# A change to a kernel

A Trainium2 kernel in raw Bass. Each change is traced through the code before it is run; then its result is given, and at the end why.

## The inputs

From the reference program:

~~~python
kernel_name = 'mk_conv_preact_d4_conv_nchw16_r4_77368a'
~~~

The reference program's inputs, by name, type and shape:

~~~text
x: float32 [8, 16, 128, 128]
L0_conv_w_experts: float32 [3, 16, 16, 3, 3]
L0_conv_bias: float32 [16]
L0_conv_fc_w: float32 [3, 16]
L0_conv_fc_b: float32 [3]
L1_conv_weight: float32 [16, 1, 3, 3]
L3_conv_w1: float32 [64, 128]
L3_conv_w2: float32 [64, 64]
L3_conv_w3: float32 [64, 64]
L3_conv_w4: float32 [64, 64]
L3_conv_w5: float32 [64, 64]
~~~

## The kernel

This version passes the check below. Parts that the changes do not touch are left out, as marked.

~~~python
from contextlib import ExitStack
import numpy as np
import concourse.bass as bass
from concourse import mybir
F32 = mybir.dt.float32
F32R = mybir.dt.float32r
ALU = mybir.AluOpType
ACT = mybir.ActivationFunctionType
AX = mybir.AxisListType
B, C, H, W = 8, 16, 128, 128
R = 8
K = H // R
P = R * C
N = K * W
Q = 4
KB = K // Q
CH = KB * W
EXPERTS = 3
HID = 64
M = P // 32
# ... lines 21 to 24 left out
WIN = 2 * R * C // 4
ORDER = (0, 2, 1, 3)
LAYERS = 4
# ... lines 28 to 48 left out
        at, cols = 0, []
# ... lines 50 to 57 left out
def build(nc, x, w_experts, conv_bias, fc_w, fc_b, w_depth, w1, w2, w3, w4, w5, con_early, con_channel, con_late, out):
    with ExitStack() as ctx:
# ... lines 60 to 63 left out
        def sem(name):
            return ctx.enter_context(nc.semaphore(name))
        def const(name, rows=None):
# ... lines 67 to 70 left out
        y1 = sb("y1", [P, K, W + 2])
# ... lines 72 to 119 left out
        pz = pb("pz", [P, M, CH])
        pc = pb("pc", [P, 2, CH])
        po = pb("po", [P, CH])
# ... lines 123 to 135 left out
        y0_written = sem("y0_written")
        y1_written = sem("y1_written")
# ... lines 138 to 151 left out
        conv_evac = [sem(f"conv_evac{k}") for k in range(3)]
        route_step = sem("route_step")
        logits_mm = sem("logits_mm")
        route_exp = sem("route_exp")
        mix_step = sem("mix_step")
        spread_step = sem("spread_step")
# ... lines 158 to 164 stand in the diff
        out_evac = sem("out_evac")
        out_stored = sem("out_stored")
        xv = x.rearrange("b c (k r) w -> b r c k w", r=R)
        ov = out.rearrange("b c (k r) w -> b r c k w", r=R)
        def sample(i, j=None):
            if j is None:
                return xs[:, bass.ds(i * N, N)]
            return xs[:, bass.ds(i * N + j * CH, CH)]
        def blocks(t, j):
            return t[:, j * KB:(j + 1) * KB, :]
# ... lines 175 to 182 left out
        SPREAD = 5
        WIN0 = 14 * 16
        WIN1 = 12 * 16
# ... lines 186 to 215 stand in the diff
            return not isinstance(i, int) or 0 <= i < B
        def part_before(t, p):
            if p:
                return t - 1, p - 1
            return None if isinstance(t, int) and t == 1 else (t - 2, Q - 1)
        def rounds(eng, one):
# ... lines 222 to 226 left out
        def spread(eng, i):
            eng.wait_ge(mix_step, i * MIX + MIX)
            if not (isinstance(i, int) and i == 0):
                eng.wait_ge(conv_mm[0], 2 * i)
# ... lines 231 to 238 left out
            eng.wait_ge(spread_step, i * SPREAD + 2)
            eng.tensor_tensor(t0[:, :, :], t0[:, :, :], tpart[:, 0, :, :], ALU.add).then_inc(spread_step, 1)
            eng.wait_ge(spread_step, i * SPREAD + 4)
            eng.tensor_tensor(t0[:, :, :], t0[:, :, :], tpart[:, 1, :, :], ALU.add).then_inc(spread_step, 1)
        def around(y, win, h, last):
            a, b = h * WIN, WIN - h * WIN
            lo, hi = h * K // 2, (h + 1) * K // 2
            first, end = max(lo, 1), min(hi, K - 1)
# ... lines 247 to 253 left out
        def windows0(eng, i, halves, last):
            for h in halves:
                eng.wait_ge(y0_written, Y0 * i + Y0 // 2 * (h + 1))
                for dst, rows in around(y0, win0, h, False):
                    eng.dma_start(dst, rows).then_inc(win0_in, 16)
                dst, rows = ((win0[1][3 * C:4 * C, K - 1:K], y0[6 * C:7 * C, K - 1:K]) if h else
                             (win0[0][0:C, 0:1], y0[C:2 * C, 0:1]))
                eng.dma_start(dst, rows).then_inc(win0_in, 16)
            if last:
                eng.wait_ge(y0_written, Y0 * i + Y0)
                for h in range(2):
                    for dst, rows in around(y0, win0, h, True):
# ... lines 266 to 276 stand in the diff
        def stacks(eng, i, h):
            eng.wait_ge(near_rows, Q * i + 2 * h + 2)
            if not (isinstance(i, int) and i == 0):
                eng.nop(nofuse=True)
                eng.wait_ge(z_mm, zn(i - 1, 2 * h + 1, 0, M - 1))
                eng.nop(nofuse=True)
            lo, hi = h * K // 2, (h + 1) * K // 2
            up, down = max(lo, 1), max(lo - 1, 0)
            for m in range(M):
                a, b = max(2 * m - 1, 0), min(2 * m + 3, R)
                top, bottom = C * (a - 2 * m + 1), C * (b - 2 * m)
                eng.dma_start(stack[m][top:3 * C, lo:hi], near_sum[C * a:C * (2 * m + 2), lo:hi]).then_inc(stack_in[h], 16)
                eng.dma_start(stack[m][3 * C:5 * C, lo:hi], y3[2 * C * m:2 * C * m + 2 * C, lo:hi, 1:W + 1]).then_inc(stack_in[h], 16)
                eng.dma_start(stack[m][5 * C:5 * C + bottom, lo:hi], near_sum[2 * C * m:C * b, lo:hi]).then_inc(stack_in[h], 16)
            eng.dma_start(stack[0][0:C, up:hi], near_sum[7 * C:P, up - 1:hi - 1]).then_inc(stack_in[h], 16)
            eng.dma_start(stack[3][7 * C:P, down:hi - 1], near_sum[0:C, down + 1:hi]).then_inc(stack_in[h], 16)
        block = ctx.enter_context(nc.Block())
        @block.sync
        def _(sp):
            def load(i):
                sp.dma_start(xs[:, bass.ds(i * N, N)].rearrange("p (k w) -> p k w", w=W), xv[i]).then_inc(x_loaded, 16)
            def load_rows(i, first, end):
                sp.dma_start(xs[first * C:end * C, i * N:(i + 1) * N].rearrange("p (k w) -> p k w", w=W),
                             xv[i][first:end]).then_inc(x_loaded, 16)
            load(0)
            sp.dma_start(tables[0], con_early).then_inc(s_early, 16)
            def store(j):
                sp.wait_ge(out_evac, Q * j + Q)
                sp.dma_start(ov[j] if isinstance(j, int) else ov[bass.ds(j, 1)].rearrange("b r c k w -> (b r) c k w"),
                             xs[:, bass.ds(j * N, N)].rearrange("p (k w) -> p k w", w=W)).then_inc(out_stored, 16)
            def one(t):
# ... lines 308 to 313 left out
                first = isinstance(t, int) and t == 1
# ... lines 315 to 351 left out
            sp.wait_ge(out_stored, B * LOAD)
        @block.gpsimd
        def _(pool):
# ... lines 355 to 357 left out
            pool.memset(win1[1][:, K - 1, :], 0.0).then_inc(zeroed, 1)
            for at in (0, W + 1):
                pool.memset(y1[:, :, at:at + 1], 0.0).then_inc(zeroed, 1)
            pool.memset(y2[:, :], 0.0).then_inc(zeroed, 1)
            pool.memset(box_sum[:, 0, :], 0.0).then_inc(zeroed, 1)
            pool.memset(box_sum[:, K + 1, :], 0.0).then_inc(zeroed, 1)
            pool.memset(stack[0][:, 0, :], 0.0).then_inc(zeroed, 1)
            pool.memset(stack[3][:, K - 1, :], 0.0).then_inc(zeroed, 1)
            pool.wait_ge(zeroed, N_ZEROED)
            pool.wait_ge(s_early, 16)
            def scales(i, k):
                pool.wait_ge(stat_step[k], i * STAT + Q + 3)
                pool.tensor_tensor(nv[k][:, 0:1], gs[k][:, 0:1], gs[k][:, 0:1], ALU.mult).then_inc(stat_step[k], 1)
                pool.wait_ge(stat_step[k], i * STAT + Q + 4)
                pool.nop(nofuse=True)
# ... lines 373 to 379 stand in the diff
                pool.tensor_scalar(st[k][:, 1:2], gs[k][:, 0:1], st[k][:, 0:1], -1.0, ALU.mult, ALU.mult).then_inc(norm_step[k], 1)
            def pool_features(i):
                pool.wait_ge(norm_step[0], i * NORM + NORM)
                if isinstance(i, int) and i == 0:
                    pool.wait_ge(s_channel, 16 * N_CHANNEL_DMA)
                else:
                    pool.wait_ge(route_step, i * ROUTE)
                pool.nop(nofuse=True)
                pool.tensor_scalar(pooled[:, :], gs[0][0:C, 2:3], st[0][0:C, 0:1], st[0][0:C, 1:2], ALU.mult, ALU.add).then_inc(route_step, 1)
                pool.wait_ge(route_step, i * ROUTE + 1)
                pool.nop(nofuse=True)
                pool.tensor_scalar(fcp[:, :], fcT[:, :], pooled[:, 0:1], None, ALU.mult).then_inc(route_step, 1)
            def mix(i):
# ... lines 393 to 397 left out
                for e in range(1, EXPERTS):
# ... lines 399 to 403 left out
                    pool.tensor_tensor(wmix[:, 0, :], wmix[:, 0, :], wmix[:, 1, :], ALU.add).then_inc(mix_step, 1)
            def normal2(i, c):
# ... lines 406 to 408 left out
                rows = rows2(c)
                one, two = (st[2][:, n:n + 1].unsqueeze(2).to_broadcast([P, KB, W]) for n in range(2))
                pool.tensor_tensor(rows, sample(i, c).rearrange("p (k w) -> p k w", w=W), one, ALU.mult).then_inc(y2_scaled, 1)
                pool.wait_ge(y2_scaled, Q * i + c + 1 - Q)
                pool.tensor_tensor(rows, rows, two, ALU.add).then_inc(y2_written, 1)
            def normal0(i, c):
# ... lines 415 to 417 left out
                rows = blocks(y0, c)[:, :, 1:W + 1]
                one, two = (st[0][:, n:n + 1].unsqueeze(2).to_broadcast([P, KB, W]) for n in range(2))
                pool.tensor_tensor(rows, sample(i, c).rearrange("p (k w) -> p k w", w=W), one, ALU.mult).then_inc(y0_scaled, 1)
                pool.wait_ge(y0_scaled, Q * i + c + 1 - 3 * Q)
                pool.tensor_tensor(rows, rows, two, ALU.add).then_inc(y0_written, 1)
                if c % 2:
                    half = slice((c - 1) * KB, (c + 1) * KB)
                    pool.wait_ge(y0_written, Y0 * i + 2 * c)
                    pool.nop(nofuse=True)
                    pool.tensor_copy(y0[:, half, 0:1], y0[:, half, 2:3]).then_inc(y0_written, 1)
                    pool.tensor_copy(y0[:, half, W + 1:W + 2], y0[:, half, W - 1:W]).then_inc(y0_written, 1)
# ... lines 429 to 433 left out
            def near_sums(i, c):
# ... lines 435 to 439 left out
                y, o = blocks(y3, c), blocks(near_sum, c)
                pool.tensor_tensor(o, y[:, :, 0:W], y[:, :, 1:W + 1], ALU.add).then_inc(near_pairs_done, 1)
                pool.wait_ge(near_pairs_done, Q * i + c - 1)
                if isinstance(i, int) and i == 0 and c == 2:
# ... lines 444 to 449 stand in the diff
                    pool.wait_ge(box_rows, Q * t + Q)
                    for c in range(Q):
                        normal0(t + 2, c)
                    mix(t + 2)
                    spread(pool, t + 2)
                if has(t):
                    edges3(t)
# ... lines 457 to 465 stand in the diff
                        normal2(t + 1, c)
            scales(0, 0)
            pool_features(0)
            mix(0)
            spread(pool, 0)
            scales(0, 1)
# ... lines 472 to 476 left out
            pool_features(2)
            scales(0, 2)
            scales(1, 1)
            edges3(0)
            scales(0, 3)
            for c in range(2, Q):
# ... lines 483 to 490 stand in the diff
            rounds(pool, one)
        @block.scalar
        def _(act):
# ... lines 494 to 507 left out
            def normal0(i, c):
# ... lines 509 to 512 left out
                act.activation(blocks(y0, c)[:, :, 1:W + 1], sample(i, c).rearrange("p (k w) -> p k w", w=W), ACT.Identity,
                               bias=st[0][:, 1:2], scale=st[0][:, 0:1]).then_inc(y0_written, 1)
                if c % 2:
                    rows = slice((c - 1) * KB, (c + 1) * KB)
# ... lines 517 to 576 stand in the diff
                normal0(1, c)
            act.wait_ge(conv_mm[0], 2)
            windows0(act, 1, (1,), False)
# ... lines 580 to 587 stand in the diff
            rounds(act, one)
        @block.tensor
        def _(pe):
            def group_sums(i, k, freed=None):
                pe.wait_ge(stat_step[k], i * STAT + Q + 2)
                if freed:
                    pe.wait_ge(stat_step[freed[1]], freed[0] * STAT + Q + 3)
                last = pe.matmul(psm[:, 16 * k:16 * k + 2], const("group"), ms[k][:, :], start=True, stop=True)
                if k == 0:
                    last = pe.matmul(psm[:, 2:3], const("chan"), ms[k][:, 0:1], start=True, stop=True)
                last.then_inc(sums_mm[k], 1)
            def logits(i, freed=None):
                pe.wait_ge(route_step, i * ROUTE + 2)
                if freed:
                    pe.wait_ge(stat_step[freed[1]], freed[0] * STAT + Q + 3)
                pe.matmul(psm[:, 8:8 + EXPERTS], const("ones", C), fcp[:, :], start=True, stop=True).then_inc(logits_mm, 1)
            def box_band(i, c, d):
# ... lines 605 to 612 stand in the diff
                        pe.wait_ge(conv_evac[1], Q * i + Q)
                    if isinstance(i, int) and i == 0 and c == 0:
                        pe.wait_ge(matrices, 1)
                    pe.wait_ge(box_rows, Q * i + c + 1)
                if d == 2 and c < Q - 1:
                    pe.wait_ge(box_rows, Q * i + c + 2)
                mm = pe.matmul(chunk_bank(i, c), box_mat[:, d, :], box_sum[:, c * KB + d:(c + 1) * KB + d, RAD:RAD + W],
                               start=d == 0, stop=d == 2)
                if d == 2:
                    mm.then_inc(conv_mm[2], 1)
            def conv_taps(i, k, n, taps):
                if taps[0] == 0:
                    own = isinstance(i, int) and (i == 0 or (i, k) == (1, 0))
                    if own and i + k:
                        pe.wait_ge(conv_evac[1 - k], 2 * n + 2)
                    if n:
                        if not own:
                            pe.wait_ge(conv_evac[k], Q * i + 2)
                    elif k == 1:
# ... lines 632 to 638 stand in the diff
                            pe.wait_ge(conv_evac[1], Q * i)
                        pe.wait_ge(spread_step, SPREAD * i + SPREAD)
                        pe.wait_ge(win0_in, WIN0 * i + WIN0)
                    pe.nop(nofuse=True)
                mat, win = (t1, win1) if k else (t0, win0)
                for kw in taps:
                    for m in range(4):
                        for h in range(2):
                            rows = slice((m + h) % 2 * WIN, (m + h) % 2 * WIN + WIN)
                            last = pe.matmul(pair_banks(i, k, n)[2 * C * m:2 * C * m + 2 * C, h, :], mat[rows, kw, :],
# ... lines 649 to 657 stand in the diff
                        elif not (isinstance(j, int) and j == 0):
                            pe.wait_ge(g_written, zn(j - 1, Q - 1, LAYERS - 1, m))
                        if isinstance(j, int) and j == 0 and q == 0 and m % 2 == 0:
                            pe.wait_ge(conv_evac[2 - m], (2, 2 * Q)[m // 2])
                        if m == 0 and q < 2:
                            pe.wait_ge(stack_in[q], STACK * j + STACK)
                    else:
                        pe.wait_ge(g_written, zn(j, q, l - 1, m))
                    pe.nop(nofuse=True)
                    for rows, to in ((top, bottom), (bottom, top)) if m % 2 else ((top, top), (bottom, bottom)):
                        src = g[rows, m, :] if l else blocks(stack[m], q)[rows]
                        last = pe.matmul(pz[to, m, :], wT[rows, l, rows], src, start=True, stop=True)
# ... lines 670 to 737 stand in the diff
                          start=True, stop=True)
                pe.matmul(pc[:, 0, 500:509], const("spread", C), wd_in[:, :], start=True, stop=True)
                pe.matmul(pc[:, 0, 510:511], const("spread", C), bias_in[:, :], start=True, stop=True)
                pe.matmul(pc[:, 0, 440:440 + EXPERTS], const("ones", 1), fcb_in[:, :], start=True, stop=True).then_inc(setup_pe, 1)
# ... lines 742 to 762 left out
            conv_taps(1, 0, 0, range(3))
            conv_taps(1, 0, 1, range(3))
            for c in range(Q):
                for d in range(3):
                    box_band(0, c, d)
# ... lines 768 to 774 stand in the diff
            rounds(pe, one)
            last_layer(B - 1, Q - 1)
        @block.vector
        def _(dve):
            def setup_natural():
                dve.wait_ge(s_weights, 16 * N_WEIGHT_DMA)
                dve.wait_ge(zeroed, 2)
                dve.tensor_reduce(w1eff[:, :], w1raw[:, :].rearrange("p (c e) -> p c e", e=8), AX.X, ALU.add).then_inc(setup_dve, 1)
                dve.wait_ge(setup_dve, 2)
                for p in range(2):
                    half = slice(p * HID, (p + 1) * HID)
# ... lines 786 to 789 left out
            def setup_channels():
# ... lines 791 to 794 left out
                dve.tensor_copy(fcb[:, :], pc[:, 0, 440:440 + EXPERTS]).then_inc(setup_dve, 1)
            def setup_transposed():
                dve.wait_ge(setup_pe, 2)
                dve.tensor_copy(wT[:, :, :].rearrange("p m n -> p (m n)"), pz[:, 0, :]).then_inc(setup_dve, 1)
# ... lines 799 to 802 left out
            def setup_depthwise():
                dve.wait_ge(s_late, 16)
                for kh in range(3):
                    for kw in range(3):
                        if kh:
                            dve.wait_ge(setup_dve, 4 + 3 * kh + kw)
# ... lines 809 to 812 left out
            def chunk_stats(i, k, c):
                if k == 0:
                    if c == 0:
                        dve.wait_ge(x_loaded, loaded(i))
                else:
                    dve.wait_ge(conv_evac[k - 1], Q * i + (ORDER.index(c) if k < 3 else c) + 1)
                dve.nop(nofuse=True)
                dve.bn_stats(bn[k][:, c, :], sample(i, c)).then_inc(stat_step[k], 1)
            def merge_stats(i, k):
                dve.wait_ge(stat_step[k], i * STAT + Q)
                dve.nop(nofuse=True)
                dve.bn_aggr(ms[k][:, :], bn[k][:, :, :].rearrange("p q s -> p (q s)")).then_inc(stat_step[k], 1)
                dve.wait_ge(stat_step[k], i * STAT + Q + 1)
                dve.scalar_tensor_tensor(out=ms[k][:, 1:2], in0=ms[k][:, 0:1], scalar=ms[k][:, 0:1], in1=ms[k][:, 1:2],
                                         op0=ALU.mult, op1=ALU.add).then_inc(stat_step[k], 1)
            def group_var(i, k):
                n = 3 if k == 0 else 2
                dve.wait_ge(sums_mm[k], i + 1)
                dve.tensor_copy(gs[k][:, 0:n], psm[:, 16 * k:16 * k + n]).then_inc(stat_step[k], 1)
            def softmax_in(i):
                dve.wait_ge(logits_mm, i + 1)
                if isinstance(i, int) and i == 0:
                    dve.wait_ge(setup_dve, 1)
                dve.tensor_tensor(logit[:, :], psm[:, 8:8 + EXPERTS], fcb[:, :], ALU.add).then_inc(route_step, 1)
                dve.wait_ge(route_step, i * ROUTE + 3)
                dve.tensor_reduce(nmax[:, :], logit[:, :], AX.X, ALU.max, negate=True).then_inc(route_step, 1)
            def route_out(i):
                dve.wait_ge(route_exp, i + 1)
                dve.reciprocal(nmax[:, :], ex[:, EXPERTS:EXPERTS + 1]).then_inc(route_step, 1)
                dve.wait_ge(route_step, i * ROUTE + 5)
                dve.tensor_scalar(route[:, :], ex[:, 0:EXPERTS], nmax[:, 0:1], None, ALU.mult).then_inc(route_step, 1)
            def evacuate(i, k, c):
                if k < 2:
                    dve.wait_ge(conv_mm[k], 2 * i + c % 2 + 1)
                    o = pair_banks(i, k, c % 2)[:, c // 2, :]
                else:
                    dve.wait_ge(conv_mm[k], Q * i + c + 1)
                    o = chunk_bank(i, c)
                if k == 0:
                    ins = dve.scalar_tensor_tensor(out=sample(i, c), in0=o, scalar=bias0[:, 0:1], in1=sample(i, c),
                                                   op0=ALU.add, op1=ALU.add)
                elif k == 1:
                    ins = dve.tensor_tensor(sample(i, c), o, sample(i, c), ALU.add)
                else:
# ... lines 857 to 885 stand in the diff
            def box_scan(i, c):
                if c == 0:
                    if not (isinstance(i, int) and i == 0):
                        dve.wait_ge(conv_mm[2], Q * i)
                        for h in range(2):
                            dve.wait_ge(stack_in[h], STACK * i)
                dve.wait_ge(y2_written, Q * i + c + 1)
                n = KB * PITCH
                dve.tensor_tensor_scan(own_rows(box_sum, c).rearrange("p k w -> p (k w)"), y2[:, c * n + BOX:(c + 1) * n + BOX],
                                       y2[:, c * n:(c + 1) * n], 0.0, ALU.add, ALU.subtract).then_inc(box_rows, 1)
            def normal3(i, h):
                if h == 0:
                    dve.wait_ge(norm_step[3], i * NORM + NORM)
                rows = slice(h * K // 2, (h + 1) * K // 2)
                dve.tensor_scalar(y3[:, rows, 1:W + 1], sample(i).rearrange("p (k w) -> p k w", w=W)[:, rows, :], st[3][:, 0:1],
                                  st[3][:, 1:2], ALU.mult, ALU.add).then_inc(y3_written, 1)
            def normal2_first():
                dve.wait_ge(norm_step[2], NORM)
                dve.wait_ge(zeroed, N_ZEROED)
                for c in range(Q):
                    dve.tensor_scalar(rows2(c), sample(0, c).rearrange("p (k w) -> p k w", w=W), st[2][:, 0:1], st[2][:, 1:2],
                                      ALU.mult, ALU.add).then_inc(y2_written, 1)
            def near_first():
                normal3(0, 0)
                normal3(0, 1)
                dve.wait_ge(y3_edges, 2)
                dve.wait_ge(y3_written, 2)
                for c in range(2):
                    y, o = blocks(y3, c), blocks(near_sum, c)
# ... lines 915 to 1006 stand in the diff
            def stats_of(i, k, chunks):
                for c in chunks:
                    chunk_stats(i, k, c)
            for c in range(Q):
                chunk_stats(0, 0, c)
# ... lines 1012 to 1057 left out
            evacuate(0, 2, 3)
            chunk_stats(0, 3, 3)
            merge_stats(0, 3)
            group_var(0, 3)
            near_first()
# ... lines 1063 to 1069 stand in the diff
            stats_of(1, 2, (1, 3))
            merge_stats(1, 2)
            group_var(1, 2)
            rounds(dve, one)
            output(B - 1, Q - 1)
# ... lines 1075 to 1094 left out
~~~

## The check

Each version is built for the chip and then run in the instruction-level simulator with its race detector on. The run must end, and the outputs must be finite and agree with the reference within bounds. A version can fail by a data race, a semaphore race, a deadlock, NaN or inf, wrong values, a read of memory that it has not written, or a refusal by the build. The simulator fills memory that was never written with NaN and refuses most reads of bytes that still belong to an earlier tile. The race detector takes semaphore waits and drains, with what follows from them, as order. Queue order serves between TensorE's matmuls and transposes, except in the row-tile case below; on another engine it does not order a compute instruction's write after an earlier compute instruction's read, whatever the distance. It also counts as data races, when nothing orders them, two engines on one PSUM bank and 32-partition quadrant, reads included; two matmuls from different row tiles of one tiling mode into one bank and quadrant; and two Pool instructions in which different Q7 cores both read or both write the same 16 partitions, the cores being counted from each operand's start partition. A wait on an engine's compute instruction covers its earlier compute instructions. Most reads of SBUF or PSUM bytes last written under another tensor's name are refused, padding included.

## Change 1, to the kernel above

~~~diff
--- before.py
+++ after.py
@@ -158,7 +158,6 @@
         folded = sem("folded")
         z_mm = sem("z_mm")
         relu_done = sem("relu_done")
-        clip_done = sem("clip_done")
         exp_done = sem("exp_done")
         g_written = sem("g_written")
         out_mm = sem("out_mm")
@@ -186,30 +185,20 @@
         LOAD = 16
         STACK = 14 * 16
         Y0 = 8
+        Y1 = 4
+        HALVES = 2 * LAYERS
         def zn(j, q, l, m):
             return j * (Q * LAYERS * M) + (q * LAYERS + l) * M + m + 1
-        def clips(j, q):
-            return (1, 3) if isinstance(j, int) and (j == B - 1 or j == B - 2 and q == 0) else ()
-        def carried(j, q):
-            return isinstance(j, int) and j == B - 1 and q < Q - 1
-        def steps(j, q, l, m, counted):
-            n = sum(LAYERS * len(counted(i, p)) for i in range(j + 1) for p in range(Q) if (i, p) < (j, q))
-            c = counted(j, q)
-            return n + l * len(c) + c.index(m) + 1
-        def clip_n(j, q, l, m):
-            return steps(j, q, l, m, clips)
-        def relu_n(j, q, l, m):
-            if not isinstance(j, int):
-                return zn(j, q, l, m)
-            return steps(j, q, l, m, lambda i, p: [a for a in range(M) if a not in clips(i, p)])
         def elus(l):
             return g_last if l == LAYERS - 1 else g
+        def pair_of(t, a):
+            return t[:, 2 * a:2 * a + 2, :].rearrange("p m n -> p (m n)")
         def pair_banks(i, k, n):
             return pz[:, 2:4, :] if isinstance(i, int) and (i, k, n) in ((0, 0, 1), (0, 1, 1), (1, 0, 1)) else pc
         def chunk_bank(i, c):
             if isinstance(i, int) and i == 0:
                 return pz[:, c, :] if c < 2 else pc[:, c - 2, :]
-            return pc[:, c % 2, :]
+            return po[:, :] if c == Q - 1 else pc[:, c % 2, :]
         def loaded(i):
             return LOAD if isinstance(i, int) and i == 0 else LOAD * (i + 2)
         def has(i):
@@ -266,11 +255,11 @@
                         eng.dma_start(dst, rows).then_inc(win0_in, 16)
         def windows1(eng, i, halves, last):
             for h in halves:
-                eng.wait_ge(y1_written, 2 * i + h + 1)
+                eng.wait_ge(y1_written, Y1 * i + 2 * h + 2)
                 for dst, rows in around(y1, win1, h, False):
                     eng.dma_start(dst, rows).then_inc(win1_in, 16)
             if last:
-                eng.wait_ge(y1_written, 2 * i + 2)
+                eng.wait_ge(y1_written, Y1 * i + Y1)
                 for h in range(2):
                     for dst, rows in around(y1, win1, h, True):
                         eng.dma_start(dst, rows).then_inc(win1_in, 16)
@@ -373,7 +362,7 @@
                 pool.tensor_scalar(nv[k][:, 1:2], gs[k][:, 1:2], nv[k][:, 0:1], EPS, ALU.subtract, ALU.add).then_inc(stat_step[k], 1)
                 pool.wait_ge(stat_step[k], i * STAT + STAT)
                 if k < 2 and not (isinstance(i, int) and i == 0):
-                    pool.wait_ge((y0_written, y1_written)[k], (Y0, 2)[k] * i)
+                    pool.wait_ge((y0_written, y1_written)[k], (Y0, Y1)[k] * i)
                 pool.tensor_tensor(st[k][:, 0:1], nv[k][:, 1:2], const("neg_half"), ALU.pow).then_inc(norm_step[k], 1)
                 pool.wait_ge(norm_step[k], i * NORM + 1)
                 pool.nop(nofuse=True)
@@ -444,6 +433,9 @@
                     pool.wait_ge(near_rows, 2)
                 pool.tensor_tensor(o, o, y[:, :, 2:W + 2], ALU.add).then_inc(near_rows, 1)
             def one(t):
+                if has(t + 2):
+                    scales(t + 2, 0)
+                    pool_features(t + 2)
                 if has(t + 1):
                     scales(t + 1, 1)
                 if has(t + 2):
@@ -457,9 +449,6 @@
                     scales(t, 3)
                     for c in range(Q):
                         near_sums(t, c)
-                if has(t + 3):
-                    scales(t + 3, 0)
-                    pool_features(t + 3)
                 if has(t + 1):
                     scales(t + 1, 2)
                     for c in range(Q):
@@ -483,8 +472,6 @@
                 near_sums(0, c)
             mix(2)
             spread(pool, 2)
-            scales(3, 0)
-            pool_features(3)
             scales(1, 2)
             for c in range(Q):
                 normal2(1, c)
@@ -517,60 +504,40 @@
                     act.wait_ge(y0_written, Y0 * i + 2 * c)
                     act.copy(y0[:, rows, 0:1], y0[:, rows, 2:3]).then_inc(y0_written, 1)
                     act.copy(y0[:, rows, W + 1:W + 2], y0[:, rows, W - 1:W]).then_inc(y0_written, 1)
-            def normal1(i, half):
-                if half == 0:
+            def normal1(i, c):
+                if c == 0:
                     act.wait_ge(norm_step[1], i * NORM + NORM)
                     if not (isinstance(i, int) and i == 0):
                         act.wait_ge(win1_in, WIN1 * i)
-                rows = slice(half * K // 2, (half + 1) * K // 2)
-                act.activation(y1[:, rows, 1:W + 1], sample(i).rearrange("p (k w) -> p k w", w=W)[:, rows, :], ACT.Abs,
+                act.activation(blocks(y1, c)[:, :, 1:W + 1], sample(i, c).rearrange("p (k w) -> p k w", w=W), ACT.Abs,
                                bias=st[1][:, 1:2], scale=st[1][:, 0:1]).then_inc(y1_written, 1)
             def softmax_exp(i):
                 act.wait_ge(route_step, i * ROUTE + 4)
                 act.activation(ex[:, 0:EXPERTS], logit[:, :], ACT.Exp, bias=nmax[:, 0:1],
                                accum_out=ex[:, EXPERTS:EXPERTS + 1]).then_inc(route_exp, 1)
-            def elu(j, q, l):
-                def relu(m):
+            def elu(j, q, l, a):
+                for m in (2 * a, 2 * a + 1):
                     act.wait_ge(z_mm, zn(j, q, l, m))
                     act.activation(u[:, m, :], pz[:, m, :], ACT.Relu, scale=-1.0, bias=0.0).then_inc(relu_done, 1)
-                def exp(m):
-                    if m in clips(j, q):
-                        act.wait_ge(clip_done, clip_n(j, q, l, m))
-                        act.activation(u[:, m, :], u[:, m, :], ACT.Exp).then_inc(exp_done, 1)
-                    else:
-                        act.wait_ge(relu_done, relu_n(j, q, l, m))
-                        act.activation(u[:, m, :], u[:, m, :], ACT.Exp, scale=-1.0).then_inc(exp_done, 1)
-                if clips(j, q):
-                    relu(0)
-                    exp(0)
-                    exp(1)
-                    relu(2)
-                    exp(2)
-                    exp(3)
-                else:
-                    relu(0)
-                    for m in range(1, M):
-                        relu(m)
-                        exp(m - 1)
-                    exp(M - 1)
+                act.wait_ge(relu_done, zn(j, q, l, 2 * a + 1))
+                act.activation(pair_of(u, a), pair_of(u, a), ACT.Exp, scale=-1.0).then_inc(exp_done, 2)
             def one(t):
                 first = isinstance(t, int) and t == 1
                 for p in range(4):
                     for l in range(LAYERS):
-                        at = 4 * p + l
-                        elu(t - 1, p, l)
-                        if has(t + 1):
-                            if at - first in (4, 5):
-                                normal1(t + 1, at - first - 4)
-                        if has(t + 2):
-                            if at == 5 + first:
+                        for a in range(2):
+                            at = HALVES * p + 2 * l + a
+                            elu(t - 1, p, l, a)
+                            if has(t + 1) and at - 3 * first in (5, 6, 7, 8):
+                                normal1(t + 1, at - 3 * first - 5)
+                            if has(t + 2) and at == 13:
                                 softmax_exp(t + 2)
             for c in range(Q):
                 normal0(0, c)
             softmax_exp(0)
             windows0(act, 0, (1,), False)
-            normal1(0, 0)
-            normal1(0, 1)
+            for c in range(Q):
+                normal1(0, c)
             windows1(act, 0, (1,), False)
             softmax_exp(1)
             for c in range(Q):
@@ -580,8 +547,8 @@
             softmax_exp(2)
             for c in range(Q):
                 normal0(2, c)
-            normal1(1, 0)
-            normal1(1, 1)
+            for c in range(Q):
+                normal1(1, c)
             act.wait_ge(conv_mm[1], 2)
             windows1(act, 1, (1,), False)
             stacks(act, 0, 1)
@@ -605,8 +572,10 @@
                 if d == 0:
                     if isinstance(i, int) and i == 0:
                         pe.wait_ge(conv_evac[0], Q + max(c - 1, 0))
-                    elif c >= 2:
-                        pe.wait_ge(conv_evac[2], Q * i + c - 1)
+                    elif c == 2:
+                        pe.wait_ge(conv_evac[2], Q * i + 1)
+                    elif c == 3:
+                        pe.wait_ge(out_evac, Q * (i - 1) + 1)
                     elif has(i + 1):
                         pe.wait_ge(conv_evac[0], Q * (i + 1) + c + 3)
                     else:
@@ -632,7 +601,7 @@
                         if isinstance(i, int) and i == 0:
                             pe.wait_ge(setup_dve, SETUP_DVE)
                         else:
-                            pe.wait_ge(conv_evac[2], Q * i)
+                            pe.wait_ge(conv_evac[2], Q * i - 1)
                         pe.wait_ge(win1_in, WIN1 * i + WIN1)
                     else:
                         if not own:
@@ -649,9 +618,9 @@
                                              blocks(win[m // 2], n + 2 * h)[rows, :, kw:kw + W], start=kw == 0, stop=kw == 2)
                 if taps[-1] == 2:
                     last.then_inc(conv_mm[k], 1)
-            def layer(j, q, l):
+            def layer(j, q, l, a):
                 top, bottom = slice(0, HID), slice(HID, P)
-                for m in range(M):
+                for m in (2 * a, 2 * a + 1):
                     if l == 0:
                         if q > 0:
                             pe.wait_ge(g_written, zn(j, q - 1, LAYERS - 1, m))
@@ -670,68 +639,49 @@
                     last.then_inc(z_mm, 1)
             def last_layer(j, q):
                 pe.wait_ge(g_written, zn(j, q, LAYERS - 1, M - 1))
+                if q == 1 and has(j + 1):
+                    pe.wait_ge(conv_evac[2], Q * (j + 1) + Q)
+                pe.nop(nofuse=True)
                 for m in range(M):
                     last = pe.matmul(po[32 * m:32 * m + 32, :], w5T[:, :], elus(LAYERS - 1)[:, m, :],
                                      start=True, stop=True)
                 last.then_inc(out_mm, 1)
+            box_at = {5: ((0, 0),), 6: ((0, 1),), 7: ((0, 2), (1, 0)), 8: ((1, 1),), 10: ((1, 2),), 11: ((2, 0),),
+                      12: ((2, 1),), 13: ((2, 2),), 14: ((3, 0),), 15: ((3, 1), (3, 2))}
+            last_at = {1: 0, 9: 1, 19: 2, 25: 3}
+            taps1_at = {16: (0, 0), 17: (0, 1), 18: (0, 2), 20: (1, 0), 21: (1, 1), 22: (1, 2)}
+            taps0_at = {24: (0, 0), 26: (0, 1), 27: (0, 2), 29: (1, 0), 30: (1, 1), 31: (1, 2)}
             def one(t):
                 first = isinstance(t, int) and t == 1
                 for p in range(4):
                     for l in range(LAYERS):
-                        at = 4 * p + l
-                        layer(t - 1, p, l)
-                        if l == 0 and part_before(t, p):
-                            last_layer(*part_before(t, p))
-                        if has(t):
-                            if at == 2:
-                                box_band(t, 0, 0)
-                                box_band(t, 0, 1)
-                            if at == 3:
-                                box_band(t, 0, 2)
-                                box_band(t, 1, 0)
-                            if at == 4:
-                                box_band(t, 1, 1)
-                            if at == 5:
-                                box_band(t, 1, 2)
-                                box_band(t, 2, 0)
-                            if at == 6:
-                                box_band(t, 2, 1)
-                                box_band(t, 2, 2)
-                            if at == 7:
-                                box_band(t, 3, 0)
-                                box_band(t, 3, 1)
-                            if at == 8:
-                                box_band(t, 3, 2)
-                        if has(t + 1):
-                            if first and at < 2:
-                                conv_taps(t + 1, 0, at, range(3))
-                            elif at == 0:
-                                conv_taps(t + 1, 0, 1, (2,))
-                            if at == 9:
-                                conv_taps(t + 1, 1, 0, (0, 1))
-                            if at == 10:
-                                conv_taps(t + 1, 1, 0, (2,))
-                            if at == 11:
-                                conv_taps(t + 1, 1, 1, (0, 1))
-                            if at == 12:
-                                conv_taps(t + 1, 1, 1, (2,))
-                        if has(t + 2):
-                            if at == 13:
-                                conv_taps(t + 2, 0, 0, (0, 1))
-                            if at == 14:
-                                conv_taps(t + 2, 0, 0, (2,))
-                            if at == 15:
-                                conv_taps(t + 2, 0, 1, (0, 1))
-                        if at == 3 + first and has(t + 1):
-                            group_sums(t + 1, 1)
-                        if at == 4 + first and has(t + 2):
-                            logits(t + 2, (t + 1, 1))
-                        if at == 9 and has(t):
-                            group_sums(t, 3)
-                        if at == 10 and has(t + 3):
-                            group_sums(t + 3, 0)
-                        if at == 14 and has(t + 1):
-                            group_sums(t + 1, 2)
+                        for a in range(2):
+                            at = HALVES * p + 2 * l + a
+                            layer(t - 1, p, l, a)
+                            if at in last_at and part_before(t, last_at[at]):
+                                last_layer(*part_before(t, last_at[at]))
+                            if has(t):
+                                for c, d in box_at.get(at, ()):
+                                    box_band(t, c, d)
+                            if has(t + 1):
+                                if at in taps1_at:
+                                    n, kw = taps1_at[at]
+                                    conv_taps(t + 1, 1, n, (kw,))
+                                if first and at in (0, 2):
+                                    conv_taps(t + 1, 0, at // 2, range(3))
+                            if has(t + 2) and at in taps0_at:
+                                n, kw = taps0_at[at]
+                                conv_taps(t + 2, 0, n, (kw,))
+                            if has(t + 2) and at == 0:
+                                group_sums(t + 2, 0, (t, 2))
+                            if has(t + 1) and at == 3 + 3 * first:
+                                group_sums(t + 1, 1)
+                            if has(t + 2) and at == 8:
+                                logits(t + 2, (t + 1, 1))
+                            if has(t) and at == 18:
+                                group_sums(t, 3)
+                            if has(t + 1) and at == 26:
+                                group_sums(t + 1, 2)
             def spread_channels():
                 pe.wait_ge(s_channel, 16 * N_CHANNEL_DMA)
                 pe.matmul(pc[:, 0, 0:EXPERTS * C * 9], const("spread", C), wc_in[:, :, :].rearrange("c n t -> c (n t)"),
@@ -768,7 +718,6 @@
                 if c == 1:
                     group_sums(1, 1)
             group_sums(0, 3)
-            group_sums(3, 0)
             conv_taps(1, 1, 0, range(3))
             conv_taps(1, 1, 1, range(3))
             group_sums(1, 2)
@@ -857,29 +806,10 @@
                     ins = dve.scalar_tensor_tensor(out=sample(i, c), in0=o, scalar=1.0 / (BOX * BOX), in1=sample(i, c),
                                                    op0=ALU.mult, op1=ALU.add)
                 ins.then_inc(conv_evac[k], 1)
-            def elu(j, q, l):
-                def clip(m):
-                    dve.wait_ge(z_mm, zn(j, q, l, m))
-                    dve.tensor_scalar(u[:, m, :], pz[:, m, :], 0.0, None, ALU.min).then_inc(clip_done, 1)
-                def join(l, m, q=q):
-                    dve.wait_ge(exp_done, zn(j, q, l, m))
-                    dve.scalar_tensor_tensor(out=elus(l)[:, m, :], in0=u[:, m, :], scalar=-1.0, in1=pz[:, m, :],
-                                             op0=ALU.add, op1=ALU.max).then_inc(g_written, 1)
-                if not clips(j, q):
-                    for m in range(M):
-                        join(l, m)
-                    return
-                if l > 0:
-                    join(l - 1, 3)
-                elif q > 0 and carried(j, q - 1):
-                    join(LAYERS - 1, 3, q - 1)
-                clip(1)
-                join(l, 0)
-                join(l, 1)
-                clip(3)
-                join(l, 2)
-                if l == LAYERS - 1 and not carried(j, q):
-                    join(l, 3)
+            def join(j, q, l, a):
+                dve.wait_ge(exp_done, zn(j, q, l, 2 * a + 1))
+                dve.scalar_tensor_tensor(out=pair_of(elus(l), a), in0=pair_of(u, a), scalar=-1.0, in1=pair_of(pz, a),
+                                         op0=ALU.add, op1=ALU.max).then_inc(g_written, 2)
             def output(j, q):
                 dve.wait_ge(out_mm, Q * j + q + 1)
                 dve.tensor_tensor(sample(j, q), po[:, :], sample(j, q), ALU.add).then_inc(out_evac, 1)
@@ -915,92 +845,82 @@
                     dve.tensor_tensor(o, y[:, :, 0:W], y[:, :, 1:W + 1], ALU.add).then_inc(near_pairs_first, 1)
                     dve.wait_ge(near_pairs_first, c + 1)
                     dve.tensor_tensor(o, o, y[:, :, 2:W + 2], ALU.add).then_inc(near_rows, 1)
+            output_at = {1: 0, 10: 1, 20: 2, 26: 3}
             def one(t):
                 first = isinstance(t, int) and t == 1
                 for p in range(4):
                     for l in range(LAYERS):
-                        at = 4 * p + l
-                        elu(t - 1, p, l)
-                        if l == 0 and part_before(t, p):
-                            output(*part_before(t, p))
-                        if has(t + 1):
-                            if first and at < 2:
-                                evacuate(t + 1, 0, at)
-                                evacuate(t + 1, 0, at + 2)
-                            elif at == 0:
-                                evacuate(t + 1, 0, 1)
-                                evacuate(t + 1, 0, 3)
-                            if first and at == 2:
-                                chunk_stats(t + 1, 1, 0)
-                                chunk_stats(t + 1, 1, 2)
-                            if at == 1 + 2 * first:
-                                chunk_stats(t + 1, 1, 1)
-                            if at == 2 + first:
-                                chunk_stats(t + 1, 1, 3)
-                                merge_stats(t + 1, 1)
-                            if at == 3 + first:
-                                group_var(t + 1, 1)
-                            if at == 10:
-                                evacuate(t + 1, 1, 0)
-                                evacuate(t + 1, 1, 2)
-                            if at == 11:
-                                chunk_stats(t + 1, 2, 0)
-                                chunk_stats(t + 1, 2, 2)
-                            if at == 12:
-                                evacuate(t + 1, 1, 1)
-                                evacuate(t + 1, 1, 3)
-                            if at == 13:
-                                chunk_stats(t + 1, 2, 1)
-                                chunk_stats(t + 1, 2, 3)
-                                merge_stats(t + 1, 2)
-                            if at == 14:
-                                group_var(t + 1, 2)
-                        if has(t):
-                            if at == 1:
-                                box_scan(t, 0)
-                            if at == 2:
-                                box_scan(t, 1)
-                            if at == 3:
-                                box_scan(t, 2)
-                            if at == 4:
-                                evacuate(t, 2, 0)
-                                chunk_stats(t, 3, 0)
-                            if at == 5:
-                                evacuate(t, 2, 1)
-                                box_scan(t, 3)
-                            if at == 6:
-                                evacuate(t, 2, 2)
-                                chunk_stats(t, 3, 1)
-                                chunk_stats(t, 3, 2)
-                            if at == 8:
-                                evacuate(t, 2, 3)
-                                chunk_stats(t, 3, 3)
-                                merge_stats(t, 3)
-                            if at == 9:
-                                group_var(t, 3)
-                            if at in (10, 11):
-                                normal3(t, at - 10)
-                        if has(t + 2):
-                            if at == 4 + first:
-                                softmax_in(t + 2)
-                            if at == 6 + first:
-                                route_out(t + 2)
-                            if at == 14:
-                                evacuate(t + 2, 0, 0)
-                                evacuate(t + 2, 0, 2)
-                            if at == 15:
-                                chunk_stats(t + 2, 1, 0)
-                                chunk_stats(t + 2, 1, 2)
-                        if has(t + 3):
-                            if at == 7:
-                                chunk_stats(t + 3, 0, 0)
-                                chunk_stats(t + 3, 0, 1)
-                                chunk_stats(t + 3, 0, 2)
-                            if at == 9:
-                                chunk_stats(t + 3, 0, 3)
-                                merge_stats(t + 3, 0)
-                            if at == 12:
-                                group_var(t + 3, 0)
+                        for a in range(2):
+                            at = HALVES * p + 2 * l + a
+                            join(t - 1, p, l, a)
+                            near_stage(t, at)
+                            next_stage(t + 1, at, first)
+                            full_stage(t + 2, at)
+                            if at in output_at and part_before(t, output_at[at]):
+                                output(*part_before(t, output_at[at]))
+                            if has(t + 3):
+                                if at in (17, 25, 29, 30):
+                                    chunk_stats(t + 3, 0, (17, 25, 29, 30).index(at))
+                                if at == 30:
+                                    merge_stats(t + 3, 0)
+            def near_stage(i, at):
+                if not has(i):
+                    return
+                if at in (3, 5, 7, 9):
+                    box_scan(i, (at - 3) // 2)
+                if at in (8, 11, 13, 15):
+                    evacuate(i, 2, (8, 11, 13, 15).index(at))
+                if at in (8, 11, 13, 16):
+                    chunk_stats(i, 3, (8, 11, 13, 16).index(at))
+                if at == 16:
+                    merge_stats(i, 3)
+                if at == 18:
+                    group_var(i, 3)
+                if at in (20, 21):
+                    normal3(i, at - 20)
+            def next_stage(i, at, first):
+                if not has(i):
+                    return
+                if first:
+                    if at in (0, 2):
+                        evacuate_pair(i, 0, at // 2)
+                    if at in (1, 4):
+                        stats_of(i, 1, (0, 2) if at == 1 else (1, 3))
+                    if at == 4:
+                        merge_stats(i, 1)
+                    if at == 6:
+                        group_var(i, 1)
+                else:
+                    if at == 0:
+                        stats_of(i, 1, (1, 3))
+                    if at == 1:
+                        merge_stats(i, 1)
+                    if at == 3:
+                        group_var(i, 1)
+                if at in (18, 22):
+                    evacuate_pair(i, 1, (at - 18) // 4)
+                if at == 19:
+                    chunk_stats(i, 2, 0)
+                if at == 23:
+                    stats_of(i, 2, (2, 1))
+                if at == 24:
+                    chunk_stats(i, 2, 3)
+                    merge_stats(i, 2)
+                if at == 26:
+                    group_var(i, 2)
+            def full_stage(i, at):
+                if not has(i):
+                    return
+                if at == 0:
+                    group_var(i, 0)
+                if at == 12:
+                    softmax_in(i)
+                if at == 14:
+                    route_out(i)
+                if at in (27, 31):
+                    evacuate_pair(i, 0, (at - 27) // 4)
+                if at == 28:
+                    stats_of(i, 1, (0, 2))
             def evacuate_pair(i, k, n):
                 for c in (n, n + 2):
                     evacuate(i, k, c)
@@ -1063,7 +983,6 @@
             route_out(2)
             stats_of(3, 0, range(Q))
             merge_stats(3, 0)
-            group_var(3, 0)
             evacuate_pair(1, 1, 0)
             stats_of(1, 2, (0, 2))
             evacuate_pair(1, 1, 1)
~~~

### Trace

**Step 1. Hunks in order.**
- `clip_done` is removed.
- Constants: `Y1 = 4` and `HALVES = 8` are added, the clip counters go, `pair_of` is new, and `chunk_bank(i>=1, 3)` becomes `po`.
- `windows1` and the `scales` y1 count are scaled by `Y1`.
- Pool `one`: `scales(t+2,0)` and `pool_features(t+2)` now open the round. The preamble calls for 3 go.
- ACT: `normal1` works per chunk (4 increments). `elu` takes pair `a`: two Relus, then one Exp over 1024 columns with +2. Steps are now 0..31.
- PE: waits for box chunks 2 and 3, `conv_evac[2] >= Q*i - 1`, `layer` per pair, a new wait in `last_layer`, and a new schedule.
- DVE: `join` per pair with +2, schedules split into stages, and `group_var(3,0)` moved into round 1.

**Step 2. Counters of the ELU.** Each layer gives z_mm +4, relu_done +4, exp_done +2+2 and g_written +2+2.
- For j=0, q=0, l=0, a=0, Exp waits `relu_done >= zn(..,1)` = 2, join waits exp_done 2, and g_written goes 0 to 2. The PE waits for m=0 and m=1 are 1 and 2, and one increment meets both.
- For a=1 the values are 4, 4, 4. For j=1, q=2, l=3, a=1, zn = 64+44+3+1 = 112, and 28 layers times 4 is 112.

Each of these semaphores has one incrementing engine, so no second source can meet a wait. The Trainium skill says compute semaphores step by 1, as a summary rule. Whether the builder refuses +2 is not shown, and this stays a residual risk.

**Step 3. Operands of the pair.** `pair_of(pz, a)` is 1024 contiguous fp32 over two banks, read by VectorE. The Trainium skill states that trn2 may read several PSUM banks in one instruction. Only one input is PSUM, and the output is SBUF. Exp on `u` is SBUF to SBUF. Legal.

**Step 4. Hazards on u, pz, g, g_last.** Does Relu of layer l+1 overwrite `u` while join l reads it? `layer` waits `g_written zn(j,q,l-1,m)`, and Relu waits that layer's z_mm, so no. ACT on banks 2,3 and DVE on banks 0,1 are disjoint. `g_last` is read by `last_layer` at PE steps 1, 9, 19, 25. It is rewritten by joins 6 and 7, 14 and 15, 22 and 23, 30 and 31, each behind z_mm of a later PE layer. For l=0, q=0 the waits on g_written of j-1, or on conv_evac for j=0, remain.

**Step 5. po shared by box chunk 3 and the last layer.** In round t, PE writes po for (t-2,3) at 1, (t-1,0) at 9, box (t,3) at 14 and 15, (t-1,1) at 19 and (t-1,2) at 25. DVE reads po at 1, 10, 15, 20, 26.
- Box 3 waits `out_evac >= Q*(t-1)+1`, which is output(t-1,0). At t=1 that is 1, at t=7 it is 25.
- (t-1,1) waits `conv_evac[2] >= Q*t+Q`, which is the evacuation at 15.
- (t-1,0) waits g_written of join 7, later on DVE than output at 1.
- (t-1,2) waits join 23, after output at 20. (t-2,3) waits join 31, after output at 26.

In round 8 `has(8)` is false and no box exists.

**Step 6. pc.** Box chunks 0 and 1 wait `conv_evac[0]` counts 3 and 4 of sample t+1, which are chunks 1 and 3, in banks 0 and 1. Chunk 2 waits `Q*i+1`, chunk 0's evacuation. `conv_taps(t+1,1,0)` waits 4t+3, after which chunks 0 to 2 are out of pc and chunk 3 lives in po.

Sample 0 differs: its chunk 3 is in `pc[:, 1]`, and `conv_taps(1,1,0)` now waits only for 3. Is that a collision with `evacuate(0,2,3)`? Just before it, PE runs `group_sums(0, 3)`, which waits stat_step[3] at Q+2, the end of `merge_stats(0,3)`. That follows `evacuate(0, 2, 3)` on DVE and `chunk_stats(0,3,3)`'s wait on it. That closes the gap.

**Step 7. psm, one bank read by DVE.** PE writes at 0 (t+2,k0), 3 (t+1,k1), 8 logits, 18 (t,k3), 26 (t+1,k2).
- Step 0 waits group_var(t,2), at DVE 26 of the round before. At t=1 that is the preamble's `group_var(1,2)`.
- Step 3 waits the merge at DVE 1, after group_var(t+2,0) at DVE 0. In round 1 it is PE 6 after merge 4.
- Logits wait group_var(t+1,1).
- Step 18 waits merge 16, after softmax_in 12.
- Step 26 waits merge 24, after group_var 18.

Every write stands behind the previous read.

**Step 8. stat_step[0] with two engines.** Stats of t+3 begin at DVE 17. Pool's two increments for t+2 must come first. softmax_in(t+2) at 12 waits logits, which wait pool_features, queued after `scales` and waiting norm_step[0]. Ordered. For k=1, the increment at 28 follows evac 18, which hangs on conv_mm[1] and so on normal1 and Pool. gs[0] is rewritten at the next DVE 0, after pool_features read it, by the same chain.

**Step 9. Deadlock, round t.**
- group_sums 0, group_var 0, Pool features, logits PE 8, softmax_in 12, exp ACT 13, route_out 14: forward only.
- merge 1, PE 3, DVE 3, Pool, normal1 at ACT 5..8, windows1, PE 16. Round 1: 4, 6, 6, 8..11, 16.
- Scans at 3, 5, 7, 9 against PE box at 5, 7 (needs 2 rows), 10 (needs 3), 13 (needs 4). Evacuations at 8, 11, 13, 15 against conv_mm at 7, 10, 13, 15.
- conv 1: PE 18, evac 18, PE 20, PE 22, evac 22. Conv 0: PE 24 needs the k=1 evacuation at 22, PE 27, evac 27, PE 29, PE 31, evac 31.
- Box 3 at PE 14 needs output at DVE 10, which needs PE 9.

No wait points to a later step. The SyncE body of `one` is left out, so its order cannot be followed.

**Step 10. y1 and statistics counts.** `windows1` half 0 of i=1 waits 6, chunks 0 and 1 of sample 1. Half 1 waits 8. `scales(2,1)` waits 8, the end of sample 1. `normal1(i,0)` waits win1_in before rewriting y1. Stats follow ORDER (0,2,1,3): k=2 chunk 0 at 19, chunks 2,1 at 23, chunk 3 at 24, after evacuations at 18 and 22. Group 0 of t+2 is merged at 30 and read next round at 0. For t=1 the preamble keeps `merge_stats(3, 0)`.

**Step 11. ELU value.** `max(exp(-relu(-z)) - 1, z)` equals the clip form, so dropping the clips leaves values unchanged.

**Step 12. Weighing.** No fault is met on the printed lines. The riskiest new access is box chunk 3 in po, closed by `pe.wait_ge(out_evac, Q * (i - 1) + 1)` and `pe.wait_ge(conv_evac[2], Q * (j + 1) + Q)`. The weakened wait for sample 0 is closed by `group_sums(0, 3)`. Residual risks are the +2 increments and the unseen SyncE order. The forecast is a pass.

Verdict before the run: it passes the check (chance of passing: 82 in 100).

### Result

The version passed the check. It also gave the right result on a Trainium2 chip.

## Why change 1 passed

A near version deadlocked:

~~~text
DeadlockException: Deadlock detected!
simulate(): machine quiescent with 17 timeline(s) still parked — deadlock:
  Core 0: PE waits for PL, PL waits for DVE, DVE waits for PE.
  The program has branches, so an instruction said to be still to come may never run.
  Core 0: PE is stuck at I-3173 (Matmult, kernel.py:562): stat_step2 (Sem111) is 18 and must be >= 25. PL I-835 (TensorTensor, kernel.py:359) would add 1, but comes 68 instructions after I-727, where PL is stuck; 35 more instructions would add to it.
[cut]
~~~

From that version to this one:

~~~diff
--- before.py
+++ after.py
@@ -674,5 +674,5 @@
                                 conv_taps(t + 2, 0, n, (kw,))
                             if has(t + 2) and at == 0:
-                                group_sums(t + 2, 0, (t + 1, 2))
+                                group_sums(t + 2, 0, (t, 2))
                             if has(t + 1) and at == 3 + 3 * first:
                                 group_sums(t + 1, 1)
~~~

The easiest place to break is the first step of a round. There PE issues `group_sums(t + 2, 0, (t, 2))`, whose matmuls write columns 0 to 2 of the PSUM tensor `psm`. VectorE reads other columns of it in `group_var(t, 2)` (32 and 33), but in the same bank, and the check counts two engines on one bank and quadrant as a race. The last earlier read of `psm` is `group_var(t, 2)`, made at step 26 of the round before, or in the prologue for t = 1. The wait is `freed[0] * STAT + Q + 3`. With nine increments per sample (Q + 5, Q = 4), round 1 asks `stat_step[2]` for 1*9 + 7 = 16.

The near version named `(t + 1, 2)`. In round 1 that asks for 2*9 + 7 = 25, which is the message's "must be >= 25". The counter stood at 18, which is two finished samples. The missing counts belong to sample 2: `group_var(t + 1, 2)` runs at DVE step 26 of the same round, behind joins that need PE's later layers. PE therefore waits for work that needs PE. The message prints the cycle PE, PL, DVE. It names a Pool TensorTensor as a later contributor, likely the one in `scales(2, 2)`.

With 16 asked and 18 reached, the wait is met and still covers the bank's last reader. The rule comes from the code (a wait must cover the latest earlier reader, not name a later one), and the message confirms the deadlock side. The version also gave the right result on the chip.

The trace in hindsight. The forecast was right. Step 7 decided it: "Step 0 waits group_var(t,2), at DVE 26 of the round before", with the prologue's `group_var(1,2)` for t = 1. That is the argument in which the near version differs. Step 9 lists the PE 0 to DVE 0 chain without restating this wait, but step 7 had placed it in the past. Recounted and sound: zn = 112 over 28 layers, `out_evac` 1 and 25, y1 counts 6 and 8, box steps 7, 10, 13, 15. Step 2 left open whether a +2 increment is refused; build and chip accepted it. Step 9 left the SyncE body open because its lines are left out; the pass shows no deadlock there.

To carry over. When a software-pipelined schedule moves a PSUM write to another step, check that its reuse wait covers the last reader already issued before that step. Compute the awaited count for the first round, since an index one sample too high waits on work behind the same engine.
